# A change to a kernel

A Trainium2 kernel in raw Bass. Each change is traced through the code before it is run; then its result is given, and at the end why.

## The inputs

From the reference program:

~~~python
kernel_name = 'mk_audio_tower_d2_tok_aud1d768_r4_823f70'
~~~

The reference program's inputs, by name, type and shape:

~~~text
x: float32 [16, 40000]
L0_tok_mel_filters: float32 [40, 51]
L0_tok_dct: float32 [13, 40]
L0_tok_w_proj: float32 [13, 192]
L0_tok_b_proj: float32 [192]
L0_attn_w_qkv: float32 [192, 576]
L0_attn_w_proj: float32 [192, 192]
L0_attn_b_proj: float32 [192]
L0_ffn_Wr: float32 [192, 8]
L0_ffn_br: float32 [8]
L0_ffn_Wgu: float32 [8, 192, 384]
L0_ffn_bgu: float32 [8, 384]
L0_ffn_Wd: float32 [8, 192, 192]
L0_ffn_bd: float32 [8, 192]
L1_attn_w_qkv: float32 [576, 192]
L1_attn_b_qkv: float32 [576]
L1_attn_w_proj: float32 [192, 192]
L1_attn_b_proj: float32 [192]
L1_attn_projection: float32 [64, 16]
L1_ffn_router_w: float32 [16, 192]
L1_ffn_w1: float32 [192, 3072]
L1_ffn_w2: float32 [3072, 192]
~~~

## The kernel

This version passes the check below. Parts that the changes do not touch are left out, as marked.

~~~python
from contextlib import ExitStack
import numpy as np
import concourse.bass as bass
from concourse import mybir
F32 = mybir.dt.float32
ALU = mybir.AluOpType
ACT = mybir.ActivationFunctionType
AX = mybir.AxisListType
B = 16
P = 125
N = 2 * P
G = 2 * B
C = 192
HEADS = 12
DH = C // HEADS
VW = DH + 1
FRAME = 100
BINS = FRAME // 2 + 1
MELS = 40
MFCC = 13
TOPK = 100
E0 = 8
T0 = E0 * C // 128
E1 = 16
T1 = 24
M = 64
EPS_LN = 1e-5
EPS_LOG = 1e-6
EPS_RELU = 1e-3
ALPHA = 1.702
LIMIT = 7.0
BIG = 3.0e38
CH = 2 * N
NCH = B * N // CH
ROUNDS = (TOPK + 7) // 8
KT = [(0, 128), (1, C - 128)]
class Chain:
    def __init__(self, eng, sem):
        self.eng, self.sem, self.k = eng, sem, 0
    def start(self):
        self.eng.sem_clear(self.sem)
        self.k = 0
    def mark(self, ins):
        self.k += 1
        ins.then_inc(self.sem, 1)
    def wait(self):
        self.eng.wait_ge(self.sem, self.k)
    def link(self, ins):
        self.mark(ins)
        self.wait()
def ge(eng, sem, value):
    if isinstance(value, int) and value <= 0:
        return
    eng.wait_ge(sem, value)
def batches(eng, body):
    body(0, 0, True, False)
    body(1, 1, False, False)
    with eng.Fori(2, B - 2, 2) as i:
        body(i, 0, False, False)
        body(i + 1, 1, False, False)
    body(B - 2, 0, False, False)
    body(B - 1, 1, False, True)
def build(nc, d, out):
    with ExitStack() as ctx:
        def sb(name, shape):
            return ctx.enter_context(nc.sbuf_tensor(name, shape, F32))
        def sem(name):
            return ctx.enter_context(nc.semaphore(name))
        bank = [ctx.enter_context(nc.psum_tensor(f"bank{i}", [128, 512], F32)) for i in range(8)]
        w = {name: sb("w_" + name, list(ap.shape)) for name, ap in d.items() if name != "frames"}
        h = sb("h", [P, G, C])
        arena = sb("arena", [128, 12 * 1000])
        at = [0]
        def phase():
            at[0] = 0
        def own(shape):
            n = int(np.prod(shape[1:]))
            at[0] += n
            assert at[0] <= arena.shape[1]
            v = arena[0:shape[0], at[0] - n:at[0]]
            names = "abcde"[:len(shape) - 1]
            if len(names) == 1:
                return v
            sizes = {k: x for k, x in zip(names, shape[1:])}
            return v.rearrange(f"p ({' '.join(names)}) -> p {' '.join(names)}", **sizes)
# ... lines 86 to 88 left out
        phase()
        frames = own([FRAME, B * N])
# ... lines 91 to 103 left out
        qk = own([128, 2, 3, 2, N])
        vaug = sb("vaug", [P, 2, 2, HEADS, VW])
        s_sb = own([P, 2, 2, N])
        work = own([P, 2, N])
        m8 = sb("m8", [P, 2, 2, 8])
        nmx = sb("nmx", [P, 2, 2, 1])
        e_sb = own([P, 2, 2, N])
        p_sb = own([P, 2, 2, N])
        pT = own([P, 2, 2, N])
# ... lines 113 to 138 left out
        hid = sb("hid", [128, 2, 2, N])
        gl = sb("gl", [128, 2, 2, N])
# ... lines 141 to 164 left out
        qk_ps, qk_set = sem("qk_ps"), sem("qk_set")
        v_ps, v_set = sem("v_ps"), sem("v_set")
        s_ps, s_set = sem("s_ps"), sem("s_set")
        top_step = sem("top_step")
        nmx_set, e_set, p_set = sem("nmx_set"), sem("e_set"), sem("p_set")
        pt_ps, pt_set, pv_ps = sem("pt_ps"), sem("pt_set"), sem("pv_ps")
# ... lines 171 to 174 left out
        proj_ps = [sem("proj_psA"), sem("proj_psC")]
        h_set = {k: sem("h_set_" + k) for k in "ABCD"}
# ... lines 177 to 198 left out
        LOADS = {
            "tok": ["dre", "dim", "melT", "dctT", "wtok", "btok"],
            "a": ["ident", "a_qk", "a_v", "a_p", "a_bp"],
# ... lines 202 to 207 left out
        MO = {0: dict(ph=1, E=E0, load="b"), 1: dict(ph=3, E=E1, load="d")}
        def mids(s):
            return s if s < E0 else s - E0
        @block.sync
        def _(sp):
            sp.dma_start(frames, d["frames"]).then_inc(loaded["tok"], 16)
            for k in ("tok", "a", "b", "c", "d"):
                for name in LOADS[k]:
                    sp.dma_start(w[name][:], d[name]).then_inc(loaded[k], 16)
        @block.gpsimd
        def _(pool):
# ... lines 219 to 226 left out
            def spread(m, b, p):
                E = MO[m]["E"]
# ... lines 229 to 242 left out
                def body(b, p, first, last, m=m):
                    if first:
                        spread(m, 0, 0)
                    if not last:
                        spread(m, b + 1, 1 - p)
                batches(pool, body)
        @block.tensor
        def _(pe):
# ... lines 251 to 253 left out
            def two_k(dst, lhs, rhs, start=True, **kw):
                for t, rows in KT:
                    ins = pe.matmul(dst, lhs(t, rows), rhs(t, rows), start=start and t == 0,
                                    stop=t == 1, **kw)
                return ins
# ... lines 259 to 264 left out
            def x_transpose(ph, b, p):
                pe.wait_ge(xn_set[ph], b + 1)
                transposes(xn[:, p, :, :], bank[0]).then_inc(xt_ps[ph], 1)
# ... lines 268 to 309 left out
            def a_qk(b, p):
                pe.wait_ge(xt_set[0], b + 1)
                for j in range(3):
                    if j != 1:
                        ge(pe, qk_set, 3 * b + j - (j == 2))
                    for i in (0, 1):
                        ins = two_k(bank[1 - j % 2][:, i * N:(i + 1) * N],
                                    lambda t, r: w["a_qk"][0:r, t, j, i, :],
                                    lambda t, r: xT[0:r, p, t, :])
                    ins.then_inc(qk_ps, 1)
            def a_v(b, p):
                pe.wait_ge(qk_set, 3 * b + 2)
                token_major(bank[0], b, p, w["a_v"], C).then_inc(v_ps, 1)
            def a_scores(b, p, s):
                pe.wait_ge(qk_set, 3 * b + s // 4 + 1)
                ge(pe, s_set, 12 * b + s - 1)
                r = 32 * (s % 4)
                for half in (0, 1):
                    ins = pe.matmul(bank[2 + s % 2][0:P, half * N:(half + 1) * N],
                                    qk[r:r + DH, p, s // 4, 0, half * P:half * P + P],
                                    qk[r:r + DH, p, s // 4, 1, :], start=True, stop=True)
                ins.then_inc(s_ps, 1)
            def a_pt(b, p, s):
                pe.wait_ge(p_set, 12 * b + s + 1)
                ge(pe, pt_set, 12 * b + s)
                for kh in (0, 1):
                    for half in (0, 1):
                        ins = pe.transpose(
                            bank[4][0:P, kh * N + half * P:kh * N + half * P + P],
                            p_sb[:, s % 2, half, kh * P:kh * P + P], ident[0:P, 0:P])
                ins.then_inc(pt_ps, 1)
            def a_pv(b, p, s):
                pe.wait_ge(pt_set, 12 * b + s + 1)
                if s == 0:
                    pe.wait_ge(v_set, b + 1)
                    ge(pe, o_set[0], b)
                for half in (0, 1):
                    at = (half * HEADS + s) * VW
                    for kh in (0, 1):
                        ins = pe.matmul(bank[5][0:P, at:at + VW],
                                        pT[:, s % 2, kh, half * P:half * P + P],
                                        vaug[:, p, kh, s, :], start=kh == 0, stop=kh == 1)
                ins.then_inc(pv_ps, 1)
            def o_transpose(k, b, dst):
                pe.wait_ge(o_set[k], b + 1)
                transposes(o_sb[:].rearrange("p g a d -> p g (a d)"), dst).then_inc(ot_ps[k], 1)
            def project(k, b, dst, wp, bp, hs):
                pe.wait_ge(ot_set[k], b + 1)
                ge(pe, hs, b)
                for half in (0, 1):
                    o = dst[0:P, half * C:(half + 1) * C]
                    bias_row(o, bp, True)
                    ins = two_k(o, lambda t, r: oT[0:r, t, half * P:half * P + P],
                                lambda t, r: wp[0:r, t, :], start=False)
                ins.then_inc(proj_ps[k], 1)
            def a_proj(b):
                project(0, b, bank[7], w["a_p"], w["a_bp"][:], h_set["A"])
            def a_body(b, p, first, last):
                if first:
                    x_transpose(0, 0, 0)
                    a_qk(0, 0)
                    a_v(0, 0)
                for s in range(HEADS):
                    a_scores(b, p, s)
                    if s >= 1:
                        a_pt(b, p, s - 1)
                    elif not first:
                        a_pt(b - 1, 1 - p, HEADS - 1)
                    if s >= 2:
                        a_pv(b, p, s - 2)
                    elif not first:
                        a_pv(b - 1, 1 - p, HEADS - 2 + s)
                    if s == 3 and not first:
                        o_transpose(0, b - 1, bank[6])
                    if s == 4 and not first:
                        a_proj(b - 1)
                    if not last:
                        if s == 7:
                            pe.wait_ge(v_set, b + 1)
                            x_transpose(0, b + 1, 1 - p)
                        if s == 8:
                            a_qk(b + 1, 1 - p)
                        if s == 9:
                            a_v(b + 1, 1 - p)
            batches(pe, a_body)
            a_pt(B - 1, 1, HEADS - 1)
            a_pv(B - 1, 1, HEADS - 2)
            a_pv(B - 1, 1, HEADS - 1)
            o_transpose(0, B - 1, bank[6])
            a_proj(B - 1)
            def route(m, b, p):
                pe.wait_ge(xt_set[MO[m]["ph"]], b + 1)
                E = MO[m]["E"]
                ge(pe, ct_set[m], b)
                token_major(bank[4], b, p, w["b_r" if m == 0 else "d_r"], E,
                            w["b_br"][:] if m == 0 else None).then_inc(lg_ps[m], 1)
            def comb_transpose(m, b, p):
                pe.wait_ge(comb_set[m], b + 1)
                E = MO[m]["E"]
# ... lines 409 to 419 left out
                    tiles = [w["d_1"][:, :, 128 * t:128 * t + 128] for t in (2 * s, 2 * s + 1)]
# ... lines 421 to 424 left out
            def m_down(m, b, p, s):
                D = bank[5 + p]
# ... lines 427 to 448 left out
                def body(b, p, first, last):
                    if first:
                        x_transpose(ph, 0, 0)
                        route(m, 0, 0)
                        comb_transpose(m, 0, 0)
                    for s in range(12):
                        m_up(m, b, p, s)
                        if s >= 2:
                            m_down(m, b, p, s - 2)
                        elif not first:
                            m_down(m, b - 1, 1 - p, 10 + s)
                        if not last:
                            if s == 4:
                                x_transpose(ph, b + 1, 1 - p)
                            if s == 5:
                                route(m, b + 1, 1 - p)
                            if s == 8:
                                comb_transpose(m, b + 1, 1 - p)
# ... lines 467 to 551 left out
        def _(sc):
# ... lines 553 to 570 left out
            def x_copy(ph, b, p, users):
                sc.wait_ge(xt_ps[ph], b + 1)
                for s, v in users:
                    ge(sc, s, v)
                sc.copy(xT[:, p, 0, :], bank[0][:, 0:N])
                sc.copy(xT[0:C - 128, p, 1, :], bank[0][0:C - 128, N:2 * N]).then_inc(xt_set[ph], 1)
            def o_copy(k, b, src):
                sc.wait_ge(ot_ps[k], b + 1)
                ge(sc, proj_ps[k], b)
                sc.copy(oT[:, 0, :], src[:, 0:N])
                sc.copy(oT[0:C - 128, 1, :], src[0:C - 128, N:2 * N]).then_inc(ot_set[k], 1)
            norm_std(0)
            def a_qk(b, p):
                for j in range(3):
                    sc.wait_ge(qk_ps, 3 * b + j + 1)
                    ge(sc, s_ps, 12 * (b - 1))
                    sc.copy(qk[:, p, j, :, :].rearrange("q i n -> q (i n)"),
                            bank[1 - j % 2][:, 0:2 * N]).then_inc(qk_set, 1)
            def a_v(b, p):
                sc.wait_ge(v_ps, b + 1)
                ge(sc, pv_ps, 12 * (b - 1))
                for half in (0, 1):
                    ins = sc.copy(vaug[:, p, half, :, 0:DH],
                                  bank[0][0:P, half * C:(half + 1) * C].rearrange("p (a d) -> p a d", a=HEADS))
                ins.then_inc(v_set, 1)
            def a_s(b, s):
                sc.wait_ge(s_ps, 12 * b + s + 1)
                ge(sc, p_set, 12 * b + s - 1)
                sc.copy(s_sb[:, s % 2, :, :].rearrange("p g n -> p (g n)"),
                        bank[2 + s % 2][0:P, 0:2 * N]).then_inc(s_set, 1)
            def a_pt(b, s):
                sc.wait_ge(pt_ps, 12 * b + s + 1)
                ge(sc, pv_ps, 12 * b + s - 1)
                sc.copy(pT[:, s % 2, :, :].rearrange("p g n -> p (g n)"),
                        bank[4][0:P, 0:2 * N]).then_inc(pt_set, 1)
            def a_exp(b, s):
                sc.wait_ge(nmx_set, 12 * b + s + 1)
                for half in (0, 1):
                    ins = sc.activation(e_sb[:, s % 2, half, :], s_sb[:, s % 2, half, :], ACT.Exp,
                                        bias=nmx[:, s % 2, half, :], scale=float(DH) ** -0.5)
                ins.then_inc(e_set, 1)
            def a_body(b, p, first, last):
                if first:
                    x_copy(0, 0, 0, [])
                    a_qk(0, 0)
                    a_v(0, 0)
                for s in range(HEADS):
                    a_s(b, s)
                    if s >= 1:
                        a_pt(b, s - 1)
                    elif not first:
                        a_pt(b - 1, HEADS - 1)
                    a_exp(b, s)
                    if s == 3 and not first:
                        o_copy(0, b - 1, bank[6])
                    if not last:
                        if s == 7:
                            x_copy(0, b + 1, 1 - p, [(v_ps, b)])
                        if s == 8:
                            a_qk(b + 1, 1 - p)
                        if s == 9:
                            a_v(b + 1, 1 - p)
            batches(sc, a_body)
            a_pt(B - 1, HEADS - 1)
            o_copy(0, B - 1, bank[6])
            def ct_copy(m, b, p):
                E = MO[m]["E"]
# ... lines 638 to 648 left out
            def r_exp(m, b):
                E = MO[m]["E"]
# ... lines 651 to 655 left out
                def body(b, p, first, last):
                    if first:
                        x_copy(ph, 0, 0, [])
                        r_exp(m, 0)
                        ct_copy(m, 0, 0)
                    for s in range(12):
                        if m == 0:
                            sc.wait_ge(gate_set, 12 * b + s + 1)
                            ge(sc, act_set, 12 * b + s - 1)
                            sc.activation(tanh[:, s % 2, :], gate[:, s % 2, :], ACT.Tanh,
                                          scale=ALPHA / 2).then_inc(tanh_set, 1)
                        else:
                            sc.wait_ge(up_ps[1], 12 * b + s + 1)
                            ge(sc, hid_set[1], 12 * b + s - 1)
                            sc.activation(gl[:, s % 2, :, :].rearrange("p i n -> p (i n)"),
                                          bank[1 + s % 3][:, 0:2 * N],
                                          ACT.Gelu_apprx_tanh).then_inc(gelu_set, 1)
                        if m == 1 and s == 5 and not first:
                            store(b - 1, 1 - p)
                        if not last:
                            if s == 4:
                                x_copy(ph, b + 1, 1 - p, [(up_ps[m], 12 * b)])
                            if s == 6:
                                r_exp(m, b + 1)
                            if s == 8:
                                ct_copy(m, b + 1, 1 - p)
# ... lines 682 to 717 left out
        def _(dv):
# ... lines 719 to 725 left out
            def carry():
                dv.memset(carrier[0:1, 0:1], 0.0)
# ... lines 728 to 735 left out
            def norm_rstd(ph):
                dv.wait_ge(std_set[ph], 1)
                dv.reciprocal(rstd[ph][:], std[:]).then_inc(rstd_set[ph], 1)
                dv.wait_ge(rstd_set[ph], 1)
            def normalise(ph, b, p):
                ge(dv, xt_ps[ph], b - 1)
                for half in (0, 1):
                    g = 2 * b + half
                    ins = dv.tensor_scalar(xn[:, p, half, :], h[:, g, :], mv[ph][:, g, 0:1],
                                           rstd[ph][:, g, :], ALU.subtract, ALU.mult)
                ins.then_inc(xn_set[ph], 1)
            def residual(ph, b, acc, ready, value, hs):
                stats.start()
                dv.wait_ge(ready, value)
                hv = h[:, bass.ds(2 * b, 2), :].rearrange("p g c -> p (g c)")
                hn = hb[:].rearrange("p g c -> p (g c)")
                ins = dv.tensor_tensor(hn, hv, acc[0:P, 0:2 * C], ALU.add)
                stats.link(ins)
                dv.tensor_copy(hv, hn).then_inc(hs, 1)
                statistics(ph, b)
# ... lines 756 to 769 left out
            top = Chain(dv, top_step)
            scale = float(DH) ** -0.5
            def top_k(b, s):
                dv.wait_ge(s_set, 12 * b + s + 1)
                ge(dv, p_set, 12 * b + s - 1)
                carry()
                top.start()
                src = [s_sb[:, s % 2, half, :] for half in (0, 1)]
                for r in range(ROUNDS):
                    for half in (0, 1):
                        top.mark(dv.max(m8[:, s % 2, half, :], src[half] if r == 0 else work[:, half, :]))
                    top.wait()
                    if r == 0:
                        ge(dv, e_set, 12 * b + s - 1)
                        dv.tensor_scalar(nmx[:, s % 2, :, :], m8[:, s % 2, :, 0:1], -scale, None,
                                         ALU.mult).then_inc(nmx_set, 1)
                    if r < ROUNDS - 1:
                        for half in (0, 1):
                            top.mark(dv.match_replace(work[:, half, :], m8[:, s % 2, half, :],
                                                      src[half] if r == 0 else work[:, half, :], -BIG))
                        top.wait()
            def mask(b, s):
                dv.wait_ge(e_set, 12 * b + s + 1)
                ge(dv, pt_ps, 12 * b + s - 1)
                kth = (TOPK - 1) % 8
                for half in (0, 1):
                    ins = dv.scalar_tensor_tensor(p_sb[:, s % 2, half, :], s_sb[:, s % 2, half, :],
                                                  m8[:, s % 2, half, kth:kth + 1], e_sb[:, s % 2, half, :],
                                                  ALU.is_ge, ALU.mult)
                ins.then_inc(p_set, 1)
            def divide(k, b, src, ready, value):
                dv.wait_ge(ready, value)
                ge(dv, ot_ps[k], b)
                v = src[0:P, 0:2 * HEADS * VW].rearrange("p (g a w) -> p (g a) w", g=2, a=HEADS)
                dv.reciprocal(rsum[:].rearrange("p g a o -> p (g a) o"), v[:, :, DH:VW]).then_inc(rsum_set[k], 1)
                dv.wait_ge(rsum_set[k], b + 1)
                dv.tensor_tensor(o_sb[:].rearrange("p g a d -> p (g a) d"), v[:, :, 0:DH],
                                 rsum[:].rearrange("p g a o -> p (g a) o").to_broadcast([P, 2 * HEADS, DH]),
                                 ALU.mult).then_inc(o_set[k], 1)
            def a_body(b, p, first, last):
                if first:
                    normalise(0, 0, 0)
                for s in range(HEADS):
                    top_k(b, s)
                    mask(b, s)
                    if s == 1 and not first:
                        divide(0, b - 1, bank[5], pv_ps, 12 * b)
                    if s == 5 and not first:
                        residual(1, b - 1, bank[7], proj_ps[0], b, h_set["A"])
                    if s == 5 and not last:
                        normalise(0, b + 1, 1 - p)
            batches(dv, a_body)
            divide(0, B - 1, bank[5], pv_ps, 12 * B)
            residual(1, B - 1, bank[7], proj_ps[0], B, h_set["A"])
            def router(m, b, p, steps):
                E = MO[m]["E"]
# ... lines 826 to 850 left out
            def m0_first(b, p, s):
                U = bank[1 + s % 3]
# ... lines 853 to 886 left out
            def finish(m, b, p):
                D = bank[5 + p]
# ... lines 889 to 900 left out
                def body(b, p, first, last):
                    if first:
                        normalise(ph, 0, 0)
                        router(m, 0, 0, steps)
                    for s in range(12):
                        if m == 0:
                            m0_first(b, p, s)
                            if s >= 1:
                                m0_second(b, p, s - 1)
                            elif not first:
                                m0_second(b - 1, 1 - p, 11)
                        else:
                            m1_hidden(b, p, s)
                        if s == 3 and not first:
                            finish(m, b - 1, 1 - p)
                        if not last:
                            if s == 3:
                                normalise(ph, b + 1, 1 - p)
                            if s == 6:
                                router(m, b + 1, 1 - p, steps)
# ... lines 921 to 976 left out
def kernel(x, L0_tok_mel_filters, L0_tok_dct, L0_tok_w_proj, L0_tok_b_proj, L0_attn_w_qkv,
# ... lines 978 to 991 left out
    wqkv = np.asarray(L0_attn_w_qkv)
# ... lines 993 to 1029 left out
    for name, v in a.items():
        arrays["in_" + name] = np.ascontiguousarray(v)
        aps[name] = nc.dram_tensor("in_" + name, v.shape, F32, kind="ExternalInput").ap()
    y = nc.dram_tensor("out_h", (B, P, 2, C), F32, kind="ExternalOutput").ap()
# ... lines 1034 to 1037 left out
~~~

## The check

Each version is built for the chip and then run in the instruction-level simulator with its race detector on. The run must end, and the outputs must be finite and agree with the reference within bounds. A version can fail by a data race, a semaphore race, a deadlock, NaN or inf, wrong values, a read of memory that it has not written, or a refusal by the build. The simulator fills memory that was never written with NaN and refuses most reads of bytes that still belong to an earlier tile. The race detector takes semaphore waits and drains, with what follows from them, as order. Queue order serves between TensorE's matmuls and transposes, except in the row-tile case below; on another engine it does not order a compute instruction's write after an earlier compute instruction's read, whatever the distance. It also counts as data races, when nothing orders them, two engines on one PSUM bank and 32-partition quadrant, reads included; two matmuls from different row tiles of one tiling mode into one bank and quadrant; and two Pool instructions in which different Q7 cores both read or both write the same 16 partitions, the cores being counted from each operand's start partition. A wait on an engine's compute instruction covers its earlier compute instructions. Most reads of SBUF or PSUM bytes last written under another tensor's name are refused, padding included.

## Change 1, to the kernel above

~~~diff
--- before.py
+++ after.py
@@ -33,6 +33,15 @@
 CH = 2 * N
 NCH = B * N // CH
 ROUNDS = (TOPK + 7) // 8
+WINDOW = 16
+AIM = TOPK - WINDOW // 2 - 0.5
+GUESS = 0.2833 / 2.7
+SLOPE = 1.0 / (2.7 * 193.2)
+FAR = 4096.0
+UH = 4
+UT = 2 * UH
+UNITS = 3 * B
+UB = 6
 KT = [(0, 128), (1, C - 128)]
 class Chain:
     def __init__(self, eng, sem):
@@ -60,6 +69,26 @@
         body(i + 1, 1, False, False)
     body(B - 2, 0, False, False)
     body(B - 1, 1, False, True)
+def unit(b, g, p, k):
+    n = g - k
+    bb, gg, pp = b + n // 3, n % 3, (p + n // 3) % 2
+    if isinstance(bb, int) and not 0 <= bb < B:
+        return None
+    return bb, gg, pp, 3 * bb + gg, 3 * pp + gg
+def periods(eng, body):
+    for b in (0, 1):
+        for g in range(3):
+            body(b, g, b)
+    with eng.Fori(2, B - 2, 2) as i:
+        for p in (0, 1):
+            for g in range(3):
+                body(i + p, g, p)
+    for b in (B - 2, B - 1, B):
+        for g in range(3):
+            body(b, g, b % 2)
+    body(B + 1, 0, (B + 1) % 2)
+def has(b):
+    return not isinstance(b, int) or 0 <= b < B
 def build(nc, d, out):
     with ExitStack() as ctx:
         def sb(name, shape):
@@ -67,17 +96,20 @@
         def sem(name):
             return ctx.enter_context(nc.semaphore(name))
         bank = [ctx.enter_context(nc.psum_tensor(f"bank{i}", [128, 512], F32)) for i in range(8)]
-        w = {name: sb("w_" + name, list(ap.shape)) for name, ap in d.items() if name != "frames"}
+        pair = sb("pair", [128, 8 * N])
+        w = {name: sb("w_" + name, list(ap.shape)) for name, ap in d.items()
+             if name not in ("frames", "d_1", "d_2")}
         h = sb("h", [P, G, C])
-        arena = sb("arena", [128, 12 * 1000])
+        arena = sb("arena", [128, UB * UT * (N + 1)])
+        late = sb("late", [128, 2 * 128 * T1 + T1 * C])
         at = [0]
         def phase():
             at[0] = 0
-        def own(shape):
+        def own(shape, area=arena):
             n = int(np.prod(shape[1:]))
             at[0] += n
-            assert at[0] <= arena.shape[1]
-            v = arena[0:shape[0], at[0] - n:at[0]]
+            assert at[0] <= area.shape[1], (at[0], area.shape)
+            v = area[0:shape[0], at[0] - n:at[0]]
             names = "abcde"[:len(shape) - 1]
             if len(names) == 1:
                 return v
@@ -86,6 +118,9 @@
         ones = sb("ones", [1, 128])
         c_log = sb("c_log", [128, 1])
         c_ln = sb("c_ln", [128, 1])
+        phase()
+        w["d_1"] = own([128, 2, 128 * T1], late)
+        w["d_2"] = own([128, T1, C], late)
         phase()
         frames = own([FRAME, B * N])
         sq = own([BINS, 2, 2, CH])
@@ -101,15 +136,37 @@
         xn = sb("xn", [P, 2, 2, C])
         xT = sb("xT", [128, 2, 2, N])
         phase()
-        qk = own([128, 2, 3, 2, N])
+        s_sb = own([P, UB, UT, N + 1])
+        phase()
+        qk = own([128, 2, 3, 2, N + 1], late)
+        work = own([P, 2, N], late)
+        e_sb = own([P, 2, 2, N], late)
+        p_sb = own([P, 2, 2, N], late)
+        pT = own([P, 2, 2, N], late)
+        rowmax = own([P, UB, UT], late)
+        nmx = own([P, UB, UT], late)
+        thr = own([P, UB, UT], late)
+        t_lo = own([P, UB, UT], late)
+        y_lo = own([P, UB, UT], late)
+        t_hi = own([P, UB, UT], late)
+        y_hi = own([P, UB, UT], late)
+        above = own([P, UB, UT], late)
+        signs = own([P, 3, UT], late)
+        tiny = own([P, 4, UT], late)
+        rank = own([P, 2, UT], late)
+        m16 = own([P, 2, 16], late)
+        m8 = own([P, 8], late)
+        k1 = own([P, 2], late)
+        kth = own([P, 2, 2], late)
+        kfull = own([P, UT], late)
+        fast = own([P, 1], late)
+        bad = own([P, 1], late)
+        badf = own([1, 1], late)
+        junk = own([P, UT * N // 2], late).bitcast(mybir.dt.bfloat16).rearrange("p (t n) -> p t n", t=UT)
+        side = ctx.enter_context(nc.sbuf_tensor("side", [P, 2, UT], mybir.dt.int32))
+        badi = ctx.enter_context(nc.sbuf_tensor("badi", [1, 1], mybir.dt.int32))
+        mk = pair[0:P, :].bitcast(mybir.dt.bfloat16).rearrange("p (m t n) -> p m t n", m=2, t=UT)
         vaug = sb("vaug", [P, 2, 2, HEADS, VW])
-        s_sb = own([P, 2, 2, N])
-        work = own([P, 2, N])
-        m8 = sb("m8", [P, 2, 2, 8])
-        nmx = sb("nmx", [P, 2, 2, 1])
-        e_sb = own([P, 2, 2, N])
-        p_sb = own([P, 2, 2, N])
-        pT = own([P, 2, 2, N])
         rsum = sb("rsum", [P, 2, HEADS, 1])
         o_sb = sb("o_sb", [P, 2, HEADS, DH])
         oT = sb("oT", [128, 2, N])
@@ -136,8 +193,8 @@
         phase()
         crows.append(own([1, E1 * N]))
         cbcs.append(own([128, 2, E1, N]))
-        hid = sb("hid", [128, 2, 2, N])
-        gl = sb("gl", [128, 2, 2, N])
+        hid, gl = (pair[:, 4 * N * i:4 * N * (i + 1)].rearrange("p (a i n) -> p a i n", a=2, i=2)
+                   for i in (0, 1))
         osb = sb("osb", [P, 2, 2, C])
         bd2 = sb("bd2", [E0, C])
         bup1 = sb("bup1", [128, T0])
@@ -166,7 +223,11 @@
         v_ps, v_set = sem("v_ps"), sem("v_set")
         s_ps, s_set = sem("s_ps"), sem("s_set")
         top_step = sem("top_step")
-        nmx_set, e_set, p_set = sem("nmx_set"), sem("e_set"), sem("p_set")
+        thr_set = [sem(f"thr_set{i}") for i in range(4)]
+        signs_set = [sem(f"signs_set{i}") for i in range(3)]
+        bad_set, bad_ps, bad_read = sem("bad_set"), sem("bad_ps"), sem("bad_read")
+        full_step = sem("full_step")
+        e_set, p_set = sem("e_set"), sem("p_set")
         pt_ps, pt_set, pv_ps = sem("pt_ps"), sem("pt_set"), sem("pv_ps")
         rsum_set = [sem("rsum_setA"), sem("rsum_setC")]
         o_set = [sem("o_setA"), sem("o_setC")]
@@ -198,7 +259,7 @@
         block = ctx.enter_context(nc.Block())
         LOADS = {
             "tok": ["dre", "dim", "melT", "dctT", "wtok", "btok"],
-            "a": ["ident", "a_qk", "a_v", "a_p", "a_bp"],
+            "a": ["iota", "ident", "a_qk", "a_v", "a_p", "a_bp"],
             "b": ["b_r", "b_br", "b_g", "b_u", "b_bg", "b_bu", "b_d", "b_bd"],
             "c": ["c_qk", "c_bqk", "c_v", "c_bv", "c_bd", "c_p", "c_bp"],
             "d": ["d_r", "d_1", "d_2"],
@@ -212,6 +273,8 @@
         def _(sp):
             sp.dma_start(frames, d["frames"]).then_inc(loaded["tok"], 16)
             for k in ("tok", "a", "b", "c", "d"):
+                if k == "d":
+                    sp.wait_ge(h_set["A"], B)
                 for name in LOADS[k]:
                     sp.dma_start(w[name][:], d[name]).then_inc(loaded[k], 16)
         @block.gpsimd
@@ -312,43 +375,58 @@
                 for j in range(3):
                     if j != 1:
                         ge(pe, qk_set, 3 * b + j - (j == 2))
+                    elif not isinstance(b, int) or b > 0:
+                        pe.wait_ge(v_set, b)
                     for i in (0, 1):
                         ins = two_k(bank[1 - j % 2][:, i * N:(i + 1) * N],
                                     lambda t, r: w["a_qk"][0:r, t, j, i, :],
                                     lambda t, r: xT[0:r, p, t, :])
                     ins.then_inc(qk_ps, 1)
             def a_v(b, p):
-                pe.wait_ge(qk_set, 3 * b + 2)
+                pe.wait_ge(qk_set, 3 * b + 3)
                 token_major(bank[0], b, p, w["a_v"], C).then_inc(v_ps, 1)
-            def a_scores(b, p, s):
-                pe.wait_ge(qk_set, 3 * b + s // 4 + 1)
-                ge(pe, s_set, 12 * b + s - 1)
-                r = 32 * (s % 4)
-                for half in (0, 1):
-                    ins = pe.matmul(bank[2 + s % 2][0:P, half * N:(half + 1) * N],
-                                    qk[r:r + DH, p, s // 4, 0, half * P:half * P + P],
-                                    qk[r:r + DH, p, s // 4, 1, :], start=True, stop=True)
-                ins.then_inc(s_ps, 1)
-            def a_pt(b, p, s):
-                pe.wait_ge(p_set, 12 * b + s + 1)
-                ge(pe, pt_set, 12 * b + s)
+            def a_scores(u):
+                b, g, p, n, _ = u
+                if g == 0:
+                    pe.wait_ge(qk_set, 3 * b + 3)
+                for s in range(UH):
+                    ge(pe, s_set, UH * n + s - 1)
+                    if s == 0:
+                        ge(pe, bad_read, n - 3)
+                    r = 32 * s
+                    for half in (0, 1):
+                        ins = pe.matmul(bank[2 + s % 2][0:P, half * (N + 1):(half + 1) * (N + 1)],
+                                        qk[r:r + DH, p, g, 0, half * P:half * P + P],
+                                        qk[r:r + DH, p, g, 1, :], start=True, stop=True)
+                    ins.then_inc(s_ps, 1)
+            def a_flag(n):
+                pe.wait_ge(bad_set, n + 1)
+                ge(pe, bad_read, n)
+                if not isinstance(n, int) or n + 3 < UNITS:
+                    pe.wait_ge(s_set, UH * (n + 3) + 3)
+                pe.transpose(bank[2][0:1, 0:P], bad[:], ident[0:P, 0:P]).then_inc(bad_ps, 1)
+            def a_pt(u, s):
+                n = u[3]
+                pe.wait_ge(p_set, UH * n + s + 1)
+                ge(pe, pt_set, UH * n + s)
                 for kh in (0, 1):
                     for half in (0, 1):
                         ins = pe.transpose(
                             bank[4][0:P, kh * N + half * P:kh * N + half * P + P],
                             p_sb[:, s % 2, half, kh * P:kh * P + P], ident[0:P, 0:P])
                 ins.then_inc(pt_ps, 1)
-            def a_pv(b, p, s):
-                pe.wait_ge(pt_set, 12 * b + s + 1)
-                if s == 0:
+            def a_pv(u, s):
+                b, g, p, n, _ = u
+                pe.wait_ge(pt_set, UH * n + s + 1)
+                if g == 0 and s == 0:
                     pe.wait_ge(v_set, b + 1)
                     ge(pe, o_set[0], b)
                 for half in (0, 1):
-                    at = (half * HEADS + s) * VW
+                    at = (half * HEADS + UH * g + s) * VW
                     for kh in (0, 1):
                         ins = pe.matmul(bank[5][0:P, at:at + VW],
                                         pT[:, s % 2, kh, half * P:half * P + P],
-                                        vaug[:, p, kh, s, :], start=kh == 0, stop=kh == 1)
+                                        vaug[:, p, kh, UH * g + s, :], start=kh == 0, stop=kh == 1)
                 ins.then_inc(pv_ps, 1)
             def o_transpose(k, b, dst):
                 pe.wait_ge(o_set[k], b + 1)
@@ -364,37 +442,36 @@
                 ins.then_inc(proj_ps[k], 1)
             def a_proj(b):
                 project(0, b, bank[7], w["a_p"], w["a_bp"][:], h_set["A"])
-            def a_body(b, p, first, last):
-                if first:
-                    x_transpose(0, 0, 0)
-                    a_qk(0, 0)
-                    a_v(0, 0)
-                for s in range(HEADS):
-                    a_scores(b, p, s)
-                    if s >= 1:
-                        a_pt(b, p, s - 1)
-                    elif not first:
-                        a_pt(b - 1, 1 - p, HEADS - 1)
-                    if s >= 2:
-                        a_pv(b, p, s - 2)
-                    elif not first:
-                        a_pv(b - 1, 1 - p, HEADS - 2 + s)
-                    if s == 3 and not first:
-                        o_transpose(0, b - 1, bank[6])
-                    if s == 4 and not first:
-                        a_proj(b - 1)
-                    if not last:
-                        if s == 7:
-                            pe.wait_ge(v_set, b + 1)
-                            x_transpose(0, b + 1, 1 - p)
-                        if s == 8:
-                            a_qk(b + 1, 1 - p)
-                        if s == 9:
-                            a_v(b + 1, 1 - p)
-            batches(pe, a_body)
-            a_pt(B - 1, 1, HEADS - 1)
-            a_pv(B - 1, 1, HEADS - 2)
-            a_pv(B - 1, 1, HEADS - 1)
+            x_transpose(0, 0, 0)
+            a_qk(0, 0)
+            def a_period(b, g, p):
+                new, old, last = unit(b, g, p, 0), unit(b, g, p, 4), unit(b, g, p, 5)
+                for s in range(UH):
+                    if s == UH - 1:
+                        if new:
+                            a_scores(new)
+                        if unit(b, g, p, 3):
+                            a_flag(3 * b + g - 3)
+                    if old:
+                        a_pt(old, s)
+                    if s == 0 and last:
+                        a_pv(last, UH - 1)
+                    if s > 0 and old:
+                        a_pv(old, s - 1)
+                    if g == 1 and s == 2 and has(b - 2):
+                        o_transpose(0, b - 2, bank[6])
+                    if g == 2 and s == 1 and has(b + 1):
+                        pe.wait_ge(v_set, b + 1)
+                        x_transpose(0, b + 1, 1 - p)
+                if g == 1:
+                    if has(b):
+                        a_v(b, p)
+                    if has(b - 2):
+                        a_proj(b - 2)
+                if g == 2 and has(b + 1):
+                    a_qk(b + 1, 1 - p)
+            periods(pe, a_period)
+            a_pv(unit(B + 1, 0, 1, 4), UH - 1)
             o_transpose(0, B - 1, bank[6])
             a_proj(B - 1)
             def route(m, b, p):
@@ -584,8 +661,9 @@
                 for j in range(3):
                     sc.wait_ge(qk_ps, 3 * b + j + 1)
                     ge(sc, s_ps, 12 * (b - 1))
-                    sc.copy(qk[:, p, j, :, :].rearrange("q i n -> q (i n)"),
-                            bank[1 - j % 2][:, 0:2 * N]).then_inc(qk_set, 1)
+                    sc.copy(qk[:, p, j, 0, 0:N], bank[1 - j % 2][:, 0:N])
+                    sc.activation(qk[:, p, j, 1, 0:N], bank[1 - j % 2][:, N:2 * N], ACT.Copy,
+                                  accum_out=qk[:, p, j, 1, N:N + 1]).then_inc(qk_set, 1)
             def a_v(b, p):
                 sc.wait_ge(v_ps, b + 1)
                 ge(sc, pv_ps, 12 * (b - 1))
@@ -593,45 +671,65 @@
                     ins = sc.copy(vaug[:, p, half, :, 0:DH],
                                   bank[0][0:P, half * C:(half + 1) * C].rearrange("p (a d) -> p a d", a=HEADS))
                 ins.then_inc(v_set, 1)
-            def a_s(b, s):
-                sc.wait_ge(s_ps, 12 * b + s + 1)
-                ge(sc, p_set, 12 * b + s - 1)
-                sc.copy(s_sb[:, s % 2, :, :].rearrange("p g n -> p (g n)"),
-                        bank[2 + s % 2][0:P, 0:2 * N]).then_inc(s_set, 1)
-            def a_pt(b, s):
-                sc.wait_ge(pt_ps, 12 * b + s + 1)
-                ge(sc, pv_ps, 12 * b + s - 1)
+            def a_s(u):
+                n, ub = u[3:]
+                ge(sc, p_set, UH * (n - 5))
+                for s in range(UH):
+                    sc.wait_ge(s_ps, UH * n + s + 1)
+                    sc.copy(s_sb[:, ub, 2 * s:2 * s + 2, :].rearrange("p t n -> p (t n)"),
+                            bank[2 + s % 2][0:P, 0:2 * (N + 1)]).then_inc(s_set, 1)
+            def a_count(u, k):
+                n, ub = u[3:]
+                sc.wait_ge(thr_set[k], n + 1)
+                ge(sc, thr_set[k + 1], n)
+                before = n + 2 if k == 2 else n
+                ge(sc, signs_set[(k + 1) % 3], min(before, UNITS) if isinstance(n, int) else before)
+                for t in range(UT):
+                    ins = sc.activation(junk[:, t, :], s_sb[:, ub, t, 0:N], ACT.Sign,
+                                        bias=thr[:, ub, t:t + 1], scale=-1.0,
+                                        accum_out=signs[:, k, t:t + 1])
+                ins.then_inc(signs_set[k], 1)
+            def a_pt(u, s):
+                n = u[3]
+                sc.wait_ge(pt_ps, UH * n + s + 1)
+                ge(sc, pv_ps, UH * n + s - 1)
                 sc.copy(pT[:, s % 2, :, :].rearrange("p g n -> p (g n)"),
                         bank[4][0:P, 0:2 * N]).then_inc(pt_set, 1)
-            def a_exp(b, s):
-                sc.wait_ge(nmx_set, 12 * b + s + 1)
-                for half in (0, 1):
-                    ins = sc.activation(e_sb[:, s % 2, half, :], s_sb[:, s % 2, half, :], ACT.Exp,
-                                        bias=nmx[:, s % 2, half, :], scale=float(DH) ** -0.5)
+            def a_exp(u, s):
+                n, ub = u[3:]
+                ge(sc, p_set, UH * n + s - 1)
+                for half in (0, 1):
+                    t = 2 * s + half
+                    ins = sc.activation(e_sb[:, s % 2, half, :], s_sb[:, ub, t, 0:N], ACT.Exp,
+                                        bias=nmx[:, ub, t:t + 1], scale=float(DH) ** -0.5)
                 ins.then_inc(e_set, 1)
-            def a_body(b, p, first, last):
-                if first:
-                    x_copy(0, 0, 0, [])
-                    a_qk(0, 0)
-                    a_v(0, 0)
-                for s in range(HEADS):
-                    a_s(b, s)
-                    if s >= 1:
-                        a_pt(b, s - 1)
-                    elif not first:
-                        a_pt(b - 1, HEADS - 1)
-                    a_exp(b, s)
-                    if s == 3 and not first:
-                        o_copy(0, b - 1, bank[6])
-                    if not last:
-                        if s == 7:
-                            x_copy(0, b + 1, 1 - p, [(v_ps, b)])
-                        if s == 8:
-                            a_qk(b + 1, 1 - p)
-                        if s == 9:
-                            a_v(b + 1, 1 - p)
-            batches(sc, a_body)
-            a_pt(B - 1, HEADS - 1)
+            x_copy(0, 0, 0, [])
+            a_qk(0, 0)
+            def a_period(b, g, p):
+                old, last = unit(b, g, p, 4), unit(b, g, p, 5)
+                for s in range(UH):
+                    if old:
+                        a_exp(old, s)
+                    if s < 3:
+                        if unit(b, g, p, 3 - s):
+                            a_count(unit(b, g, p, 3 - s), 2 - s)
+                    elif unit(b, g, p, 0):
+                        a_s(unit(b, g, p, 0))
+                    if s == 0 and last:
+                        a_pt(last, UH - 1)
+                    if s > 0 and old:
+                        a_pt(old, s - 1)
+                    if g == 2 and s == 1 and has(b + 1):
+                        x_copy(0, b + 1, 1 - p, [(v_ps, b)])
+                if g == 1:
+                    if has(b - 2):
+                        o_copy(0, b - 2, bank[6])
+                    if has(b):
+                        a_v(b, p)
+                if g == 2 and has(b + 1):
+                    a_qk(b + 1, 1 - p)
+            periods(sc, a_period)
+            a_pt(unit(B + 1, 0, 1, 4), UH - 1)
             o_copy(0, B - 1, bank[6])
             def ct_copy(m, b, p):
                 E = MO[m]["E"]
@@ -767,34 +865,120 @@
                         dv.tensor_copy(h[:, 4 * k + 2 * j:4 * k + 2 * j + 2, :], hb[:]).then_inc(tok_set, 1)
                         statistics(0, 2 * k + j)
             norm_rstd(0)
-            top = Chain(dv, top_step)
+            flag = dv.alloc_register("flag")
+            top, full = Chain(dv, top_step), Chain(dv, full_step)
             scale = float(DH) ** -0.5
-            def top_k(b, s):
-                dv.wait_ge(s_set, 12 * b + s + 1)
-                ge(dv, p_set, 12 * b + s - 1)
+            def a_start(u):
+                n, ub = u[3:]
+                dv.wait_ge(s_set, UH * (n + 1))
                 carry()
                 top.start()
-                src = [s_sb[:, s % 2, half, :] for half in (0, 1)]
-                for r in range(ROUNDS):
-                    for half in (0, 1):
-                        top.mark(dv.max(m8[:, s % 2, half, :], src[half] if r == 0 else work[:, half, :]))
-                    top.wait()
-                    if r == 0:
-                        ge(dv, e_set, 12 * b + s - 1)
-                        dv.tensor_scalar(nmx[:, s % 2, :, :], m8[:, s % 2, :, 0:1], -scale, None,
-                                         ALU.mult).then_inc(nmx_set, 1)
-                    if r < ROUNDS - 1:
-                        for half in (0, 1):
-                            top.mark(dv.match_replace(work[:, half, :], m8[:, s % 2, half, :],
-                                                      src[half] if r == 0 else work[:, half, :], -BIG))
-                        top.wait()
-            def mask(b, s):
-                dv.wait_ge(e_set, 12 * b + s + 1)
-                ge(dv, pt_ps, 12 * b + s - 1)
-                kth = (TOPK - 1) % 8
-                for half in (0, 1):
-                    ins = dv.scalar_tensor_tensor(p_sb[:, s % 2, half, :], s_sb[:, s % 2, half, :],
-                                                  m8[:, s % 2, half, kth:kth + 1], e_sb[:, s % 2, half, :],
+                top.link(dv.tensor_reduce(rowmax[:, ub, :], s_sb[:, ub, :, 0:N], AX.X, ALU.max))
+                way, mx = tiny[:, 0, :], rowmax[:, ub, :]
+                top.mark(dv.tensor_scalar(nmx[:, ub, :], mx, -scale, None, ALU.mult))
+                top.mark(dv.memset(y_lo[:, ub, :], FAR))
+                top.mark(dv.memset(y_hi[:, ub, :], -FAR))
+                top.link(dv.scalar_tensor_tensor(way, s_sb[:, ub, :, N], -1.0 / N, mx, ALU.mult, ALU.add))
+                top.link(dv.scalar_tensor_tensor(thr[:, ub, :], way, GUESS - 1.0, mx, ALU.mult, ALU.add))
+                top.mark(dv.scalar_tensor_tensor(t_lo[:, ub, :], way, -FAR * SLOPE, thr[:, ub, :],
+                                                 ALU.mult, ALU.add))
+                dv.scalar_tensor_tensor(t_hi[:, ub, :], way, FAR * SLOPE, thr[:, ub, :],
+                                        ALU.mult, ALU.add).then_inc(thr_set[0], 1)
+            def a_step(u, k):
+                n, ub = u[3:]
+                dv.wait_ge(signs_set[k], n + 1)
+                carry()
+                top.start()
+                y, a, c, t = tiny[:, 0, :], tiny[:, 1, :], tiny[:, 2, :], thr[:, ub, :]
+                dv.wait_ge(thr_set[0], 1)
+                middle = N - 2 * AIM
+                top.mark(dv.tensor_scalar(side[:, 0, :], signs[:, k, :], middle, None, ALU.is_lt))
+                top.mark(dv.tensor_scalar(side[:, 1, :], signs[:, k, :], middle, None, ALU.is_ge))
+                top.link(dv.tensor_scalar(y, signs[:, k, :], -1.0, middle, ALU.mult, ALU.add))
+                for i, (tt, yy) in enumerate(((t_lo, y_lo), (t_hi, y_hi))):
+                    top.mark(dv.copy_predicated(tt[:, ub, :], side[:, i, :], t))
+                    top.mark(dv.copy_predicated(yy[:, ub, :], side[:, i, :], y))
+                top.wait()
+                top.mark(dv.tensor_tensor(c, y_lo[:, ub, :], y_hi[:, ub, :], ALU.subtract))
+                top.link(dv.tensor_tensor(a, t_hi[:, ub, :], t_lo[:, ub, :], ALU.subtract))
+                top.mark(dv.tensor_tensor(a, a, y, ALU.mult))
+                top.link(dv.reciprocal(tiny[:, 3, :], c))
+                top.link(dv.tensor_tensor(a, a, tiny[:, 3, :], ALU.mult))
+                dv.tensor_tensor(t, t, a, ALU.add).then_inc(thr_set[k + 1], 1)
+            def a_above(u):
+                n, ub = u[3:]
+                m = n_par(u)
+                dv.wait_ge(thr_set[3], n + 1)
+                carry()
+                top.start()
+                for t in range(UT):
+                    top.mark(dv.tensor_scalar(mk[:, m, t, :], s_sb[:, ub, t, 0:N], thr[:, ub, t:t + 1],
+                                              None, ALU.is_ge, ALU.add, accum_out=above[:, ub, t:t + 1]))
+                top.wait()
+                top.link(dv.tensor_scalar(rank[:, m, :], above[:, ub, :], -1.0, TOPK - 1.0, ALU.mult, ALU.add))
+                mid = (WINDOW - 1) / 2.0
+                top.link(dv.tensor_scalar(tiny[:, 0, :], rank[:, m, :], -mid, None, ALU.add))
+                top.link(dv.tensor_tensor(tiny[:, 1, :], tiny[:, 0, :], tiny[:, 0, :], ALU.mult))
+                dv.tensor_reduce(bad[:], tiny[:, 1, :], AX.X, ALU.max).then_inc(bad_set, 1)
+            def n_par(u):
+                return (u[1] + u[2]) % 2
+            def a_full(u):
+                b, g, p, n, ub = u
+                dv.wait_ge(bad_ps, n + 1)
+                carry()
+                full.start()
+                full.mark(dv.memset(kfull[:], 0.0))
+                full.mark(dv.memset(fast[:], 1.0))
+                full.link(dv.tensor_reduce(badf[:], bank[2][0:1, 0:P], AX.X, ALU.max))
+                dv.tensor_scalar(badi[:], badf[:], (WINDOW / 2) ** 2, None, ALU.is_ge).then_inc(bad_read, 1)
+                dv.wait_ge(bad_read, n + 1)
+                carry()
+                dv.reg_load(flag, badi[0:1, 0:1])
+                with dv.If_ne(flag, 0):
+                    with dv.Fori(0, UT) as t:
+                        full.start()
+                        full.link(dv.tensor_copy(work[:, 0, :], s_sb[:, ub, bass.ds(t, 1), 0:N]))
+                        for r in range(ROUNDS):
+                            full.link(dv.max(m8[:], work[:, 0, :]))
+                            if r < ROUNDS - 1:
+                                full.link(dv.match_replace(work[:, 0, :], m8[:], work[:, 0, :], -BIG))
+                        at = (TOPK - 1) % 8
+                        full.link(dv.tensor_copy(kfull[:, bass.ds(t, 1)], m8[:, at:at + 1]))
+                    full.start()
+                    full.link(dv.memset(fast[:], 0.0))
+            def a_top(u, s):
+                n, ub = u[3:]
+                m = n_par(u)
+                top.start()
+                for half in (0, 1):
+                    t = 2 * s + half
+                    top.mark(dv.scalar_tensor_tensor(work[:, half, :], mk[:, m, t, :], -BIG,
+                                                     s_sb[:, ub, t, 0:N], ALU.mult, ALU.add))
+                top.wait()
+                for half in (0, 1):
+                    top.mark(dv.max(m16[:, half, 0:8], work[:, half, :]))
+                top.wait()
+                for half in (0, 1):
+                    top.mark(dv.match_replace(work[:, half, :], m16[:, half, 0:8], work[:, half, :], -BIG))
+                top.wait()
+                for half in (0, 1):
+                    top.mark(dv.max(m16[:, half, 8:16], work[:, half, :]))
+                top.wait()
+                for half in (0, 1):
+                    t = 2 * s + half
+                    top.mark(dv.scalar_tensor_tensor(tiny[:, 0:2, :].rearrange("p a t -> p (a t)"),
+                                                     w["iota"][:], rank[:, m, t:t + 1], m16[:, half, :],
+                                                     ALU.is_equal, ALU.mult, accum_out=k1[:, half:half + 1]))
+                top.wait()
+                top.link(dv.scalar_tensor_tensor(kth[:, s % 2, :], k1[:], fast[:, 0:1],
+                                                 kfull[:, 2 * s:2 * s + 2], ALU.mult, ALU.add))
+                dv.wait_ge(e_set, UH * n + s + 1)
+                carry()
+                ge(dv, pt_ps, UH * n + s - 1)
+                for half in (0, 1):
+                    t = 2 * s + half
+                    ins = dv.scalar_tensor_tensor(p_sb[:, s % 2, half, :], s_sb[:, ub, t, 0:N],
+                                                  kth[:, s % 2, half:half + 1], e_sb[:, s % 2, half, :],
                                                   ALU.is_ge, ALU.mult)
                 ins.then_inc(p_set, 1)
             def divide(k, b, src, ready, value):
@@ -806,19 +990,27 @@
                 dv.tensor_tensor(o_sb[:].rearrange("p g a d -> p (g a) d"), v[:, :, 0:DH],
                                  rsum[:].rearrange("p g a o -> p (g a) o").to_broadcast([P, 2 * HEADS, DH]),
                                  ALU.mult).then_inc(o_set[k], 1)
-            def a_body(b, p, first, last):
-                if first:
-                    normalise(0, 0, 0)
-                for s in range(HEADS):
-                    top_k(b, s)
-                    mask(b, s)
-                    if s == 1 and not first:
-                        divide(0, b - 1, bank[5], pv_ps, 12 * b)
-                    if s == 5 and not first:
-                        residual(1, b - 1, bank[7], proj_ps[0], b, h_set["A"])
-                    if s == 5 and not last:
+            normalise(0, 0, 0)
+            def a_period(b, g, p):
+                old = unit(b, g, p, 4)
+                if old:
+                    a_full(old)
+                for s in range(UH):
+                    if old:
+                        a_top(old, s)
+                    if s == 0 and unit(b, g, p, 1):
+                        a_start(unit(b, g, p, 1))
+                    if s >= 1 and unit(b, g, p, 4 - s):
+                        a_step(unit(b, g, p, 4 - s), 3 - s)
+                    if s == 1 and unit(b, g, p, 3):
+                        a_above(unit(b, g, p, 3))
+                    if g == 1 and s == 1 and has(b - 2):
+                        divide(0, b - 2, bank[5], pv_ps, 12 * (b - 1))
+                    if g == 2 and s == 1 and has(b - 2):
+                        residual(1, b - 2, bank[7], proj_ps[0], b - 1, h_set["A"])
+                    if g == 0 and s == 2 and has(b + 1):
                         normalise(0, b + 1, 1 - p)
-            batches(dv, a_body)
+            periods(dv, a_period)
             divide(0, B - 1, bank[5], pv_ps, 12 * B)
             residual(1, B - 1, bank[7], proj_ps[0], B, h_set["A"])
             def router(m, b, p, steps):
@@ -989,6 +1181,7 @@
     a["wtok"] = np.asarray(L0_tok_w_proj)
     a["btok"] = np.asarray(L0_tok_b_proj)[None]
     a["ident"] = np.eye(128, dtype=np.float32)
+    a["iota"] = np.tile(np.arange(16, dtype=np.float32), (P, 1))
     wqkv = np.asarray(L0_attn_w_qkv)
     z = np.zeros((C, 3, 2, 4, 32), np.float32)
     z[..., :DH] = wqkv[:, :2 * C].reshape(C, 2, 3, 4, DH).transpose(0, 2, 1, 3, 4)
~~~

### Trace

1. Hunks, in order.
- Constants: UH=4 heads and UT=8 rows per unit, UNITS=48, UB=6.
- `unit`/`periods` replace `batches` in attention; period q works on unit q-k.
- Memory: `pair` holds `mk`, then `hid`/`gl`. `late` holds the attention scratch, then `d_1`/`d_2`. `arena` holds `s_sb`.
- Semaphores: `thr_set[0..3]`, `signs_set[0..2]`, `bad_*` and `full_step` are new; `nmx_set` is gone.
- Loads: `iota` is added, and group "d" waits on `h_set["A"]`.
- TensorE: scores are 251 columns wide into banks 2/3, `a_flag` transposes into bank 2, and `a_qk`/`a_v` are re-timed.
- ScalarE: accumulating copy, `a_s`, `a_count`, `a_exp`.
- VectorE: `a_start`, `a_step`, `a_above`, `a_full`, `a_top`.

2. Does the scratch fit? `s_sb` takes 6*8*251 = 12048 floats, exactly `arena`. In `late`: qk 3012, work through pT 3500, eight [6,8] tables 384, junk 1000, and the small tiles about 130. That is near 8030 of 10752. A score bank receives 2*251 = 502 of 512 columns. `pair` takes the bytes of the former `hid` and `gl`. These close.

3. Are new bytes written before they are read? The sum column `qk[:, p, j, 1, N]` comes from `accum_out=qk[:, p, j, 1, N:N + 1]`. Index 0 is read only over 0:250. `s_sb[..., N]` comes from the 502-column copy. `signs`, `thr`, `t_lo`, `t_hi`, `y_lo` and `y_hi` are written by `a_count` and `a_start` before `a_step` reads them. `iota` is in load group "a", ahead of `ident`. Nothing unwritten appears.

4. Can `a_flag` collide in bank 2? For n=0, in period 3, it waits `s_set` >= 4*3+3 = 15, so head 2 of unit 3 has been copied out of bank 2. Head 3 uses bank 3. The next unit's head 0 waits `bad_read` >= n-3 with n=4, so 1. The VectorE instruction after the read of bank 2 increments `bad_read`. The bank is handed over by waits. Heads use row tiles 32*s; heads 0 and 2 share bank 2, with `ge(pe, s_set, UH * n + s - 1)` between them.

5. Is `bad` overwritten too early? `a_above(n)` runs in period n+3. `a_full(n)` waits `bad_ps` >= n+1 at the head of period n+4, before the next `a_above`. Ordered.

6. Is `signs[:, k]` overwritten under `a_step`? The count for unit n waits `thr_set[k+1]` >= n, and the final write of `a_step(n-1, k)` gives that. `junk` is guarded by the `signs_set[(k+1)%3]` waits. Both hold.

7. Next is `tiny`, shared by `a_start` (`way` = `tiny[:, 0, :]`), `a_step` (`y` = `tiny[:, 0, :]`), `a_above` and `a_top`. `a_start` ends with two reads of `way`. The `t_lo` write is only `top.mark`ed. The `t_hi` write increments `thr_set[0]`. Neither is waited for inside `a_start`. What orders the next writer of `tiny[:, 0, :]` after them?

8. By hand, on VectorE without an `old` unit:
- Period 1 (b=0, g=1): `a_start(u0)`, then at s=3 `a_step(u0, 0)`. It waits `signs_set[0]` >= 1, which ScalarE gives after `thr_set[0]` >= 1. That covers the reads of `way` for unit 0.
- Period 2 (b=0, g=2): s=0 runs `a_start(u1)`, which makes `thr_set[0]` 2. At s=1, `unit(…,3)` is None, so there is no step and no `a_above`. `residual` and `divide` need b-2 >= 0, `normalise` needs g=0, and there is no `a_top`.
- At s=2, `a_step(u0, 1)` waits `signs_set[1]` >= 1. It then runs `carry()` and `top.start()`, and waits `dv.wait_ge(thr_set[0], 1)`.

9. Does `signs_set[1]` >= 1 imply `a_start(u1)`? `a_count(u0, 1)` waits `thr_set[1]` >= 1. Its guard on `thr_set[2]` is 0 and its guard on `signs_set[2]` is 0. ScalarE waits for `thr_set[0]` >= 2 only in `a_count(u1, 0)`, at its s=2, later on its queue. So it does not.

10. Does `dv.wait_ge(thr_set[0], 1)` cover it? Unit 0 met that value in period 1; unit 1's `t_hi` makes it 2. The literal 1 does not grow with the unit, so it orders nothing here. Two unwaited writes to `side` follow, then `top.link(dv.tensor_scalar(y, signs[:, k, :], -1.0, middle, ...))` writes `tiny[:, 0, :]`. The link's wait comes after that write. The `t_lo` and `t_hi` instructions of `a_start(u1)` read those bytes with no wait in between. VectorE queue order does not order a write after an earlier read under the check. The Trainium skill's VectorE page likewise says that the drain between operations does not replace a semaphore. This is a write-after-read race.

11. Does it recur? Period 3 (b=1, g=0) runs `a_start(u2)`, then at s=1 `a_step(u0, 2)` writes `y` with the same gap. From period 4, `a_top(old, 1)` comes between, and its `top.wait()` covers earlier instructions, so the data hazard is confined to the start-up.

12. Is `top.start()` itself ordered? The `t_lo` increment of `top_step` is still unwaited when `a_step` in period 2 clears it, and again when `a_top(old, 1)` clears it in steady state. The skill's PSUM page says sequencer-only instructions, semaphore operations among them, do not wait for prior engine instructions to complete. This could surface as a semaphore race instead. Whether a clear is held against an unwaited increment on its own engine is less certain than the plain overlap on `tiny`.

13. Remaining places: `kth` and `m16` are re-linked for each head. `p_sb` is guarded by `pt_ps`, and `e_sb` by `p_set`. The d load into `late` waits for `h_set["A"]` = 16, after all attention readers. In `_moe_order` and other omitted bodies nothing is assumed.

14. Weighing: the unordered rewrite of `tiny[:, 0, :]` in period 2 occurs on every schedule, since no wait relates the pair. The clear of `top_step` is the second candidate. The forecast is a data race.

Verdict before the run: it fails with a data race (chance of passing: 13 in 100).

### Result

The version failed with a semaphore race.

~~~text
SemaphoreRace: DVE (I-6842) clears semaphore 149:top_step from 7 to 0 but is not ordered after these increments of it, which may then land after it:
  DVE (I-6838) (incremented it to 7)
~~~

## Trying a fix

Step 12 found this fault: increment I-6838, to 7, is the seventh count of `top_step` in `a_start`, the marked `t_lo` write; I-6842 is the clear in `a_step`. `a_start` must end by awaiting its own `thr_set[0]`, which also cures step 10's overlap on `tiny`.

~~~diff
--- before.py
+++ after.py
@@ -885,4 +885,6 @@
                 dv.scalar_tensor_tensor(t_hi[:, ub, :], way, FAR * SLOPE, thr[:, ub, :],
                                         ALU.mult, ALU.add).then_inc(thr_set[0], 1)
+                dv.wait_ge(thr_set[0], n + 1)
+                carry()
             def a_step(u, k):
                 n, ub = u[3:]
@@ -967,5 +969,5 @@
                 for half in (0, 1):
                     t = 2 * s + half
-                    top.mark(dv.scalar_tensor_tensor(tiny[:, 0:2, :].rearrange("p a t -> p (a t)"),
+                    top.mark(dv.scalar_tensor_tensor(tiny[:, 2 * half:2 * half + 2, :].rearrange("p a t -> p (a t)"),
                                                      w["iota"][:], rank[:, m, t:t + 1], m16[:, half, :],
                                                      ALU.is_equal, ALU.mult, accum_out=k1[:, half:half + 1]))
~~~

The `t_hi` instruction raises `thr_set[0]` to `n + 1` and follows `t_lo`, so the new wait covers both before any later clear or write of `tiny`. It waits only on earlier work, so no deadlock arises. The second edit separates the two halves' discarded outputs in `a_top`, within the 32 columns of `tiny`. The main risk is a later fault that the first one hid, such as unordered `carry()` writes or inaccurate counts. Chance of passing: 62 in 100.

The patched version failed with a data race.

~~~text
RaceCondition: Single-core race (core 0)
WRITE(carrier) without proper synchronization with prior op WRITE(carrier) which is DVE instruction #138, but this WRITE is only synchronized with DVE instructions through #137.
Prior Instruction I-6805 : DVE Memset wait:S[thr_set0]>=1 out=[dt.float32@carrier_set:[[4, 1], [1, 1]]] mode=Const constant=0 
Current Instruction I-6807 : DVE Memset wait:S[signs_set0]>=1 out=[dt.float32@carrier_set:[[4, 1], [1, 1]]] mode=Const constant=0 
~~~

### A second try, on top of the first

The first try cured the `top_step` clear, but its patch introduced this race. Its `carry()` in `a_start`, I-6805 waiting `thr_set0` >= 1, is instruction #138; I-6807, `carry()` in `a_step` waiting `signs_set0` >= 1, covers only #137. ScalarE's count needs `t_hi`, not the later memset. Queue order does not order these two writes of `carrier`. Change 1 has the same slip: `a_top` leaves its `carry()` unwaited before the one in `a_start` or `a_step`. Repair: link that memset; drop the added one. Linking `t_lo` lands all `top_step` increments before `t_hi`. The literal in `a_step` becomes `n + k + 1`, capped at `UNITS`: step k of unit n follows the start of unit n+k, so `tiny` is safe.

~~~diff
--- before.py
+++ after.py
@@ -881,10 +881,8 @@
                 top.link(dv.scalar_tensor_tensor(way, s_sb[:, ub, :, N], -1.0 / N, mx, ALU.mult, ALU.add))
                 top.link(dv.scalar_tensor_tensor(thr[:, ub, :], way, GUESS - 1.0, mx, ALU.mult, ALU.add))
-                top.mark(dv.scalar_tensor_tensor(t_lo[:, ub, :], way, -FAR * SLOPE, thr[:, ub, :],
+                top.link(dv.scalar_tensor_tensor(t_lo[:, ub, :], way, -FAR * SLOPE, thr[:, ub, :],
                                                  ALU.mult, ALU.add))
                 dv.scalar_tensor_tensor(t_hi[:, ub, :], way, FAR * SLOPE, thr[:, ub, :],
                                         ALU.mult, ALU.add).then_inc(thr_set[0], 1)
-                dv.wait_ge(thr_set[0], n + 1)
-                carry()
             def a_step(u, k):
                 n, ub = u[3:]
@@ -893,5 +891,6 @@
                 top.start()
                 y, a, c, t = tiny[:, 0, :], tiny[:, 1, :], tiny[:, 2, :], thr[:, ub, :]
-                dv.wait_ge(thr_set[0], 1)
+                started = n + k + 1
+                dv.wait_ge(thr_set[0], min(started, UNITS) if isinstance(n, int) else started)
                 middle = N - 2 * AIM
                 top.mark(dv.tensor_scalar(side[:, 0, :], signs[:, k, :], middle, None, ALU.is_lt))
@@ -976,5 +975,5 @@
                                                  kfull[:, 2 * s:2 * s + 2], ALU.mult, ALU.add))
                 dv.wait_ge(e_set, UH * n + s + 1)
-                carry()
+                top.link(dv.memset(carrier[0:1, 0:1], 0.0))
                 ge(dv, pt_ps, UH * n + s - 1)
                 for half in (0, 1):
~~~

`t_hi` now starts only after `top_step` reaches 7, so the next clear is ordered. The wait in `a_step` covers the reads of `way` before `y` is written. In `a_top` the linked memset completes before another `carry()`; the remaining ones already have linked operations after them. All counts awaited were raised earlier on the same queue, so no deadlock follows. A fault later in attention, or in numerical values, could still show. Chance of passing: 66 in 100.

The patched version passed the check.

The pass bears out the repair as a whole, not each hunk; no chip ran it. It cures the fault by making `t_hi` wait for `t_lo`; in `a_top` the mask now waits for the memset. The try's sentence on the remaining `carry()` calls speaks for the printed ones only; left-out lines may hold others. "`a_start` must end by awaiting" is false: this version does not. "The first try cured the `top_step` clear" rests on the code alone: that run stopped at I-6807. The split of `tiny` in `a_top` was not tested alone.

## Why change 1 failed

By the first message, a clear must be ordered after every earlier increment, since one still outstanding may land after it. The old `top_k` ended each group of marks with `top.wait()` before the next `start`.

The second run gives another rule: on VectorE, queue order does not order a write after an earlier write either. In the old `top_k` each `carry()` was followed by `top.wait()` before the next one.

A chip is exposed too (not run). The Trainium skill's PSUM page says that the sequencer waits only for dispatch, so a late increment could release a later `top` wait early.

The trace in hindsight. Step 12 found the failing clear but called it "less certain than the plain overlap on `tiny`", and step 14 ranked it second. That weighing was assumed. `top.start()` comes before the `y` write in `a_step`, so on the same period 2 path the clear is met first. So step 14's forecast, a data race, was false for this run.

Steps 7 to 10 traced the missing order correctly. Their overlap on `tiny[:, 0, :]` is a second fault by the check's stated rule, though no run reported it. In the patched version the link after `t_lo` covers one read of `way`, and the `started` wait covers both before `y` is written.

Step 11's claim about `a_top(old, 1)` concerns data only; that function's own `top.start()` comes before its `top.wait()`.

Step 13 passed over two pairs of unordered writes in `a_top`: its `carry()` against the next one, and the two halves that both wrote `tiny[:, 0:2, :]`.

To carry over. When work on one engine is interleaved over a shared counter that is cleared and restarted, count the increments and check that the last one is waited for, directly or through a later instruction's semaphore, before the next clear. A wait on a fixed value of a growing semaphore does not cover later increments. Check each rewrite of shared scratch against the earlier reads and writes of its bytes in the same way.
